# A change to a kernel

A Trainium2 kernel in raw Bass. Each change is traced through the code before it is run; then its result is given, and at the end why.

## The inputs

The reference program's inputs, by name, type and shape:

~~~text
x: float32 [2, 256, 64, 64]
L0_conv_gn_weight: float32 [256]
L0_conv_gn_bias: float32 [256]
L0_conv_qkv_weight: float32 [768, 256]
L0_conv_qkv_bias: float32 [768]
L0_conv_proj_weight: float32 [256, 256]
L0_conv_proj_bias: float32 [256]
L1_conv_gamma0: float32 [256]
L1_conv_beta0: float32 [256]
L1_conv_w0: float32 [256, 256, 3, 3]
L1_conv_gamma1: float32 [256]
L1_conv_beta1: float32 [256]
L1_conv_w1: float32 [256, 256, 3, 3]
~~~

## The kernel

This version passes the check below. Parts that the changes do not touch are left out, as marked.

~~~python
from contextlib import ExitStack
import numpy as np
import concourse.bass as bass
from concourse import mybir
ALU = mybir.AluOpType
ACT = mybir.ActivationFunctionType
F32 = mybir.dt.float32
F16 = mybir.dt.float16
AX = mybir.AxisListType
RMAX = bass.bass_isa.ReduceOp.max
P = 128
B, C, H, W = 2, 256, 64, 64
CB = C // P
HEADS = 4
HD = C // HEADS
GROUPS = 32
N = H * W
TB = 512
NB = N // TB
# ... lines 20 to 26 stand in the diff
CT = CR * W
BLOCKS = H // CR
EPS = 1e-5
GN_EPS = BN_EPS = EPS
SHIFT = 32768.0
RANGE = 4096.0
GN_MAX = float(np.sqrt(C // GROUPS * N))
BN_MAX = float(np.sqrt(B * N))
# ... lines 35 to 41 stand in the diff
XO = 4
# ... lines 43 to 49 stand in the diff
HALF_AT = KT - 4
ROWS_AT = KT - 2
def units_of(qb, kt):
    at = (qb + 1) * UNITS + kt + LEAD
    return [(at // UNITS, at % UNITS)] if at < NB * UNITS else []
def values_after(first, kt):
    if first:
        return [0] if kt == LAG - 1 else [kt - LAG] if kt > LAG else []
    if kt == LAG:
        return []
    return [kt - LAG] if kt < LAG else [kt - LAG - 1] if kt < KT - 1 else [kt - LAG - 1, kt - LAG]
def first_units(kb):
    return [(0, t * NB + kb) for t in range(QT)]
# ... lines 63 to 73 left out
def out_slot(n):
    return (n + 2) % XO
def out_stores(b, n):
    return 16 * (1 + b * (NB // XO) + n // XO)
def residual_load(b, n):
    return b * PER_BATCH + 2 * (NB - XS) + n
def unit_places():
    order = list(STAGE_UNITS)
    for qb in range(NB):
        for kt in range(KT):
            order += units_of(qb, kt)
    return {unit: i for i, unit in enumerate(order)}
# ... lines 86 to 92 stand in the diff
PS = TB // NP
SPLIT_AT = 16
LAST_BANKS = (5, 1, 2, 0)
def score_bank(it, kt, h):
    if it % NB == NB - 1:
        return LAST_BANKS[(2 * kt + h) % 4]
    return (2 * (it % NB * KT + kt) + h) % 3
def banks_free(it, kt):
    def user(i):
        return score_bank(it // NB * NB + i // (2 * KT), i // 2 % KT, i % 2)
    i = 2 * (it % NB * KT + kt)
    wanted = (user(i), user(i + 1))
    before = [j + 1 for j in range(max(i - 8, 0), i) if user(j) in wanted]
    return 2 * KT * (it // NB * NB) + max(before) if before else 0
def halves(it):
    return LAST_HALVES if it % NB == NB - 1 else DVE_HALVES
def sums_left(it):
# ... lines 110 to 115 stand in the diff
    x1_d = nc.dram_tensor("x1_scratch", (B, CB, P, N), F32, kind="Internal").ap()
    with ExitStack() as top:
        def sem(name):
            return top.enter_context(nc.semaphore(name))
        def sb(stack, name, shape, dt=F32):
            return stack.enter_context(nc.sbuf_tensor(name, shape, dt))
        ps = top.enter_context(nc.psum_tensor("ps", [P, 8, TB], F32))
        ps_s = ps[:, 0:4, :].rearrange("p (s h) n -> p s h n", s=2)
        ps_max = ps[:, 4:6, :]
# ... lines 125 to 127 left out
        const = sb(top, "const", [P, NCONST])
# ... lines 129 to 133 left out
        y_tile = sb(top, "y_tile", [P, 2, CB, TB])
# ... lines 135 to 144 left out
        xt = sb(top, "xt", [P, 2, CB, TB])
        x_used = sem("x_used")
        x_in = [sem("x_in0"), sem("x_in1")]
        y_out = [sem(f"y_out{s}") for s in range(XO)]
# ... lines 149 to 153 left out
        g.ps, g.ps_s, g.ps_max, g.ps_o, g.ps_misc, g.par, g.const = ps, ps_s, ps_max, ps_o, ps_misc, par, const
        g.signs0, g.wf, g.wsum, g.y_tile, g.wmid, g.wmid_step = signs0, wf, wsum, y_tile, wmid, wmid_step
        g.y_out, g.w_staged, g.wf_in, g.sign_done, g.wsum_ready = y_out, w_staged, wf_in, sign_done, wsum_ready
# ... lines 157 to 160 left out
        with ExitStack() as first:
            g.own = [slice(0, HD), slice(HD, P)]
            g.shift = sb(first, "shift", [P, P], F16)
            g.m_rows = sb(first, "m_rows", [P, 2, TB], F16)
            g.wst = sb(first, "wst", [P, CB, 3, P])
            g.y32 = sb(first, "y32", [P, 2, 2, TB])
            g.xn = sb(first, "xn", [P, XS, CB, TB])
# ... lines 168 to 171 left out
def middle_weights(nc, pool, g, signs, wmid, l, c):
# ... lines 173 to 176 left out
    nc.gpsimd.tensor_tensor(minus, g0, g2, ALU.add).then_inc(g.wmid_step, 1)
    pool.wait_ge(g.wmid_step, base + 1)
    nc.gpsimd.tensor_tensor(plus, minus, g1, ALU.add).then_inc(g.wmid_step, 1)
    pool.wait_ge(g.wmid_step, base + 2)
    nc.gpsimd.tensor_tensor(minus, minus, g1, ALU.subtract).then_inc(g.wmid_step, 1)
# ... lines 182 to 188 left out
def prologue(nc, x, qkv_t, proj_t, w0_t, par_d, const_d, g):
    par, const, ones = g.par, g.const, g.ones
    with ExitStack() as ctx:
        def sem(name):
            return ctx.enter_context(nc.semaphore(name))
        def sb(name, shape, dt=F32):
            return ctx.enter_context(nc.sbuf_tensor(name, shape, dt))
# ... lines 196 to 223 left out
        def _(sp):
            for i in range(B * CB):
                sp.dma_start(xf[:, i, :], x[i // CB, i % CB]).then_inc(xf_in[i], 16)
            for s in range(XS):
                sp.dma_start(g.xn[:, s], x[0, :, :, s * TB:(s + 1) * TB].rearrange("c p n -> p c n")).then_inc(
                    g.xn_in[s], 16)
                if s == 1:
                    sp.dma_start(g.wst[:].rearrange("p c j o -> p (c j o)"), qkv_t[0]).then_inc(g.w_staged, 16)
            sp.dma_start(g.wf[:], w0_t[0]).then_inc(g.wf_in, 16)
        @block.scalar
        def _(act):
# ... lines 235 to 238 left out
            act.dma_start(const[:], const_d).then_inc(const_in, 16)
# ... lines 240 to 246 left out
        def _(pool):
# ... lines 248 to 252 left out
            for h in range(2):
                s0 = g.own[h].start
                nc.gpsimd.memset(g.shift[s0:s0 + QT, :], SHIFT).then_inc(pool_set, 1)
# ... lines 256 to 259 left out
        def _(pe):
# ... lines 261 to 276 left out
            mm(g.ps[:, 1, 0:2 * B * CB], const[:, GAVG:GAVG + P], mv[:].rearrange("p a b -> p (a b)"),
               start=True, stop=True).then_inc(gmean_mm, 1)
            pe.wait_ge(dev_ready, 1)
            mm(g.ps[:, 2, 0:B * CB], const[:, GAVG:GAVG + P], dev[:], start=True, stop=True).then_inc(gdev_mm, 1)
            pe.sem_inc(g.pv_done, 1)
        @block.vector
        def _(dve):
# ... lines 284 to 291 left out
            step(v.scalar_tensor_tensor(out=xnb[:], in0=apar[:, GW:GW + 2], scalar=GN_MAX, in1=apar[:, GB:GB + 2],
                                        op0=ALU.mult, op1=ALU.add))
# ... lines 294 to 298 left out
            step(v.scalar_tensor_tensor(out=cbound[:], in0=bn[:, :, 0, :], scalar=BN_MAX, in1=bn[:, :, 1, :],
                                        op0=ALU.mult, op1=ALU.add))
            def stats(i):
                dve.wait_ge(xf_in[i], 16)
                for n in range(NB):
                    last = v.bn_stats(gn_st[:, i, n, :], xf[:, i, n * TB:(n + 1) * TB])
# ... lines 305 to 310 left out
            step(v.tensor_tensor(qkb[:], g.ps_misc[:, 0:4], apar[:, QKVB:QKVB + 4], ALU.add))
            step(v.tensor_tensor(g.proj_bias[:], g.ps_misc[:, 4:6], par[:, PB:PB + 2], ALU.add))
# ... lines 313 to 316 left out
            step(v.tensor_tensor(tmp[:], mv[:, :, 0], mvg[:, :, 0], ALU.subtract))
# ... lines 318 to 322 left out
            step(v.tensor_scalar(g.exp_scale[:], g.bound[:, 0:1], g.bound[:, 1:2], 1.0 / (RANGE * RANGE * HD ** 0.5),
# ... lines 324 to 330 left out
            v.scalar_tensor_tensor(out=var[:], in0=g.ps[:, 2, 0:B * CB], scalar=GN_EPS, in1=mvg[:, :, 1],
                                   op0=ALU.add, op1=ALU.add).then_inc(var_ready, 1)
            dve.wait_ge(std_ready, 1)
            step(v.reciprocal(var[:], std[:]))
            for b in range(B):
                s = slice(b * CB, (b + 1) * CB)
                step(v.tensor_tensor(g.gn_a[:, s], var[:, s], par[:, GW:GW + 2], ALU.mult))
                step(v.tensor_tensor(tmp[:, s], mvg[:, s, 0], g.gn_a[:, s], ALU.mult))
                step(v.tensor_tensor(g.gn_b[:, s], par[:, GB:GB + 2], tmp[:, s], ALU.subtract))
                step(v.tensor_tensor(g.gn_a[:, s], g.gn_a[:, s], rx[:], ALU.mult))
                step(v.tensor_tensor(g.gn_b[:, s], g.gn_b[:, s], rx[:], ALU.mult))
            dve.sem_inc(g.x_used, 2)
def attention(nc, x, qkv_t, w0_t, x1_d, g):
    xt, y32, wst = g.xt, g.y32, g.wst
# ... lines 345 to 351 stand in the diff
        def sb(name, shape, dt=F32):
            return ctx.enter_context(nc.sbuf_tensor(name, shape, dt))
        w_hi, w_lo = (sb(n, [P, CB, 2, P], F16) for n in ("w_hi", "w_lo"))
        x_hi, x_lo = (sb(n, [P, HS, CB, TB], F16) for n in ("x_hi", "x_lo"))
        k_hi, k_lo, q_hi, q_lo = (sb(n, [P, N], F16) for n in ("k_hi", "k_lo", "q_hi", "q_lo"))
# ... lines 357 to 363 stand in the diff
        m_max = sb("m_max", [P, 2 * QT])
        m_neg = sb("m_neg", [P, 2 * QT], F16)
        ident16 = sb("ident16", [P, P], F16)
        max_pair = [g.ps_max, g.ps[:, 6:8, :]]
        o_upper = g.ps[:, 3, :]
        def acc_dve(it):
            return g.ps[:, 4, :] if it % NB == NB - 1 else g.ps_misc
        xn_ready = [sem(f"xn_ready{c}") for c in range(CB)]
        w_scaled, w_hi_ready, w_lo_ready = sem("w_scaled"), sem("w_hi_ready"), sem("w_lo_ready")
# ... lines 373 to 381 left out
        tot_ready = sem("tot_ready")
# ... lines 383 to 385 left out
        half_copied = sem("half_copied")
# ... lines 387 to 398 left out
        def cols(i, n=TB):
            return bass.ds(i * n, n)
        @block.sync
        def _(sp):
            def load(b, n, i):
                sp.wait_ge(g.x_used, i + 1)
                sp.dma_start(xt[:, n % 2], x[b, :, :, n * TB:(n + 1) * TB].rearrange("c p n -> p c n")).then_inc(
                    g.x_in[n % 2], 16)
            def store(b, n):
                sp.wait_ge(x1_ready, (b * NB + n + 3) * CB)
                sp.dma_start(x1_d[b, :, :, n * TB:(n + 1) * TB].rearrange("c p n -> p c n"), x1t[out_slot(n)]).then_inc(
                    g.y_out[out_slot(n)], 16)
            for b in range(B):
                for hp in range(2):
# ... lines 413 to 415 left out
                    if pair < B * 2 - 1:
                        sp.wait_ge(v_done, (pair + 1) * NB)
                        sp.dma_start(wst[:].rearrange("p c j o -> p (c j o)"),
                                     qkv_t[1 - hp]).then_inc(g.w_staged, 16)
                        for s in range(XS):
                            sp.dma_start(xn[:, s], x[(pair + 1) // 2, :, :, s * TB:(s + 1) * TB].rearrange(
# ... lines 422 to 429 left out
        def _(pool):
            def split_q(it0, kb):
# ... lines 432 to 435 left out
                nc.gpsimd.tensor_tensor(q_lo[:, cols(kb)], y32[:, kb % 2, 0], q_hi[:, cols(kb)],
                                        ALU.subtract).then_inc(qlo_done, 1)
            def split_k(it0, kb):
# ... lines 439 to 442 left out
                nc.gpsimd.tensor_tensor(k_lo[:, cols(kb)], y32[:, kb % 2, 1], k_hi[:, cols(kb)],
                                        ALU.subtract).then_inc(klo_done, 1)
            def normalize_input(b, hp, n):
# ... lines 446 to 449 left out
                nc.gpsimd.tensor_scalar(xn[:, n % XS, c], xt[:, n % 2, c], g.gn_a[:, b * CB + c:b * CB + c + 1],
                                        g.gn_b[:, b * CB + c:b * CB + c + 1],
                                        ALU.mult, ALU.add).then_inc(xn_ready[c], 1)
# ... lines 453 to 456 left out
            def split_x(it0, n):
                pool.wait_ge(x_hi_ready, (it0 + n + 1) * CB)
                pool.wait_ge(x_lo_ready, (it0 + n) * CB)
                nc.gpsimd.tensor_tensor(x_lo[:, n % HS], xn[:, n % XS], x_hi[:, n % HS],
                                        ALU.subtract).then_inc(x_lo_ready, CB)
            def sums(it):
                acc = acc_pool[:, it % 2]
                for kt in range(KT):
                    n = it * KT + kt
                    pool.wait_ge(exp_done, 2 * (n + 1))
                    tile = prob[:, n % PBUF]
                    if kt == 0:
                        continue
                    if kt == 1:
                        if it >= 2:
                            pool.wait_ge(sum_ready, it - 1)
                        nc.gpsimd.tensor_tensor(acc, prob[:, (n - 1) % PBUF], tile, ALU.add).then_inc(pool_add, 2)
                        continue
                    pool.wait_ge(pool_add, n)
                    part = slice(TB, 2 * TB) if kt in halves(it) else slice(0, 2 * TB)
# ... lines 477 to 483 stand in the diff
                for hp in range(2):
                    pair = b * 2 + hp
                    it0 = pair * NB
                    for step in range(NB):
                        if step == 0:
                            for n in range(2):
                                split_k(it0, n)
                                split_q(it0, n)
                        if step + HS < NB:
# ... lines 493 to 504 left out
        def _(act):
# ... lines 506 to 515 left out
            def copy_v(it0, kb):
                act.wait_ge(v_done, it0 + kb + 1)
                nc.scalar.activation(vals[:, kb * QT:(kb + 1) * QT, :],
                                     g.ps[:, 2 + kb % 2].rearrange("p (t d) -> p t d", t=QT),
                                     ACT.Copy).then_inc(v_copied, 1)
            def softmax(it, first, last, weights_after, input_after):
                for kt in range(KT):
                    n = it * KT + kt
                    act.wait_ge(s_ready, n + 1)
                    if n >= PBUF:
                        old = n - PBUF
# ... lines 527 to 530 left out
                    for h in range(2):
                        nc.scalar.activation(prob[:, n % PBUF, h * TB:(h + 1) * TB], g.ps[:, score_bank(it, kt, h)],
                                             ACT.Exp, scale=g.exp_scale[:]).then_inc(exp_done, 1)
                    if kt == OUTPUT_AT and not first:
# ... lines 535 to 542 left out
                            split_weights(weights_after)
                    if input_after and kt % 2 == 0:
                        if 0 <= i < XS * CB:
                            normalize(input_after, i // CB, i % CB)
                        elif 0 <= i < (XS + HS) * CB:
                            split_part(input_after, i // CB - XS, i % CB)
                if last:
                    copy_half(it)
                    copy_output(it)
            def copy_half(it):
# ... lines 553 to 559 stand in the diff
                nc.scalar.activation(o_raw[:], g.ps_o, ACT.Copy).then_inc(o_copied, 1)
            def scale_weights(pair, c, j):
                act.wait_ge(g.w_staged, 16 * (pair + 1))
                nc.scalar.activation(wst[:, c, j], wst[:, c, j], ACT.Copy,
                                     scale=g.wscale[:, j, c:c + 1]).then_inc(w_scaled, 1)
            def split_weights(pair):
                act.wait_ge(w_scaled, 3 * CB * (pair + 1))
                nc.scalar.activation(w_hi[:], wst[:, :, 0:2, :], ACT.Copy).then_inc(w_hi_ready, 1)
            def normalize(pair, n, c):
                i = pair // 2 * CB + c
# ... lines 570 to 579 left out
            def split_x(pair, n):
# ... lines 581 to 585 left out
                nc.scalar.activation(x_hi[:, n % HS], xn[:, n % XS], ACT.Copy).then_inc(x_hi_ready, CB)
            def split_part(pair, n, c):
                act.wait_ge(xn_ready[c], pair * NB + n + 1)
                nc.scalar.activation(x_hi[:, n % HS, c], xn[:, n % XS, c], ACT.Copy).then_inc(x_hi_ready, 1)
            act.sem_inc(o_copied, 1)
            nc.scalar.activation(ident16[:], ident, ACT.Copy).then_inc(ident_ready, 1)
# ... lines 592 to 599 left out
            for b in range(B):
                for hp in range(2):
# ... lines 602 to 604 left out
                    for s in range(2, XO):
                        act.wait_ge(g.y_out[s], 16 * (1 + b * (NB // XO)))
# ... lines 607 to 630 left out
        def _(pe):
# ... lines 632 to 651 left out
            def project_v(b, it0, kb):
# ... lines 653 to 657 left out
                for t in range(QT):
# ... lines 659 to 662 left out
            def first_maxima(it0, units):
                for unit in units:
                    i = PLACE[unit]
                    if i == 0 and it0:
                        pe.wait_ge(half_copied, it0)
                    if i == 1:
                        pe.wait_ge(o_copied, it0 + 1)
                        pe.wait_ge(norm_done, it0 * NP + (0 if it0 // NB % 2 else NP))
# ... lines 671 to 674 left out
            def maximum(it0, unit, into):
                block, u = unit
                t, kb = u // NB, u % NB
                for h in range(2):
                    last = mm(into[:, h], q_hi[own[h], block * TB + t * P:block * TB + (t + 1) * P],
                              k_hi[own[h], kb * TB:(kb + 1) * TB], start=True, stop=True)
                last.then_inc(mx_ready, 1)
            def maxima_of(it0, units):
                for unit in units:
# ... lines 684 to 686 left out
                    for h in range(2):
                        for side in own:
                            first = block * TB + t * P + side.start
                            last = mm(g.ps_max[side, h], q_hi[own[h], first:first + HD],
                                      k_hi[own[h], kb * TB:(kb + 1) * TB], start=True, stop=True)
                    last.then_inc(mx_ready, 1)
            def max_rows(it, into):
                pe.wait_ge(ident_ready, 1)
                pe.wait_ge(m_neg_ready, it + 1)
                for h in range(2):
                    last = mm(into[h * HD:h * HD + QT, 0:P], m_neg[:, h * QT:(h + 1) * QT], ident16[:],
                              start=True, stop=True)
                last.then_inc(m_rows_ready, 1)
            def column_sums(it):
                pe.wait_ge(tot_ready, it + 1)
                for h in range(2):
                    last = mm(g.ps_misc[own[h], :], g.ones[:, 0:HD], acc_pool[:, it % 2, h * TB:(h + 1) * TB],
                              start=True, stop=True)
                last.then_inc(sum_ready, 1)
            def values(n):
                pe.wait_ge(exp_done, 2 * (n + 1))
                kt = n % KT
                for keys, into in ((own[0], g.ps_o), (own[1], o_upper)):
                    for h in range(2):
                        last = mm(into[own[h], :], vals[keys, kt, own[h]], prob[keys, n % PBUF, h * TB:(h + 1) * TB],
                                  start=(kt == 0), stop=(kt == KT - 1))
                last.then_inc(g.pv_done, 1)
            def scores(it, qb, kt):
                if banks_free(it, kt):
                    pe.wait_ge(exp_done, banks_free(it, kt))
                for k, q in ((k_hi, q_hi), (k_lo, q_hi), (k_hi, q_lo)):
                    for h in range(2):
                        for side in own:
                            first = kt * P + side.start
                            mm(g.ps[side, score_bank(it, kt, h)], k[own[h], first:first + HD], q[own[h], cols(qb)],
# ... lines 722 to 729 left out
            def query_block(it, qb):
                first, last = qb == 0, qb == NB - 1
                it0 = it - qb
                for kt in range(KT):
                    scores(it, qb, kt)
                    maxima_of(it0, units_of(qb, kt))
                    if kt == ROWS_AT and not last:
                        pe.wait_ge(half_copied, it + 1)
                        max_rows(it + 1, g.ps_misc)
                    if kt == SUMS_AT and sums_left(it):
                        column_sums(it - 1)
                    for old in values_after(first, kt):
                        if old == 0 and first:
# ... lines 743 to 747 left out
                if last:
                    for old in range(KT - LAG, KT):
                        values(it * KT + old)
            def output_projection(b, n2, s, later):
                pe.wait_ge(norm_done, b * (2 * NB * NP) + (2 * NB - later + 1) * NP)
                pe.wait_ge(x1_ready, (b * NB + n2 * 2 + s + 1) * CB)
                if s:
                    pe.wait_ge(o_summed, (b + 1) * 2 * NB)
                for m in range(CB):
                    for c in range(CB):
                        last = mm(g.ps_s[:, s, m], g.proj_w[:, c, m * P:(m + 1) * P],
                                  o_all[:, c, cols(n2 * 2 + s)], start=(c == 0), stop=(c == CB - 1))
                last.then_inc(out_ready, 1)
            for b in range(0, B):
                for hp in range(0, 2):
# ... lines 763 to 775 left out
                            project_q(it0, step + 2)
                            first_maxima(it0, visit_units(step, 3))
                        if step == NB - 1:
                            pe.wait_ge(v_copied, 2 + it0 + step)
                            max_rows(it0, g.ps[:, STAGE_ROWS])
                        project_v(b, it0, step)
                        first_maxima(it0, visit_units(step, 4))
                    pe.wait_ge(klo_done, 2 + it0 + NB)
                    pe.wait_ge(qlo_done, 2 + it0 + NB)
# ... lines 785 to 795 stand in the diff
        def _(dve):
            v = nc.vector
            dve.sem_inc(v_copied, 2)
            dve.sem_inc(norm_done, NP)
            dve.sem_inc(mx_used, 1)
            dve.sem_inc(x1_ready, 2 * CB)
            dve.sem_inc(x1_used, 2 * CB)
            for s in range(XO):
                dve.sem_inc(g.y_out[s], 16)
# ... lines 805 to 817 left out
            def split_weights(pair):
                dve.wait_ge(w_hi_ready, pair + 1)
                v.tensor_tensor(w_lo[:], wst[:, :, 0:2, :], w_hi[:], ALU.subtract).then_inc(w_lo_ready, 1)
# ... lines 821 to 823 left out
            def split_part(pair, n, c):
                dve.wait_ge(x_hi_ready, (pair * NB + n) * CB + c + 1)
                dve.wait_ge(x_lo_ready, (pair * NB + n) * CB + c)
                v.tensor_tensor(x_lo[:, n % HS, c], xn[:, n % XS, c], x_hi[:, n % HS, c],
                                ALU.subtract).then_inc(x_lo_ready, 1)
# ... lines 829 to 839 left out
            def write_max_rows(it, slot, source):
                dve.wait_ge(m_rows_ready, it + 1)
                v.tensor_tensor(m_rows[:, slot].rearrange("p (a n) -> p a n", a=QT),
                                source[:, 0:P].unsqueeze(1).to_broadcast([P, QT, P]),
                                mask, ALU.mult).then_inc(m_rows_done, 1)
            def invert(it, part):
                if part == 0:
                    dve.wait_ge(sum_ready, it + 1)
                c = slice(part * PS, (part + 1) * PS)
                v.reciprocal(g.ps_misc[:, c], g.ps_misc[:, c]).then_inc(rec_ready, 1)
            def normalize(it, part):
                if part == 0:
# ... lines 852 to 854 left out
                c = slice(part * PS, (part + 1) * PS)
                dve.wait_ge(rec_ready, it * NP + (part + 1))
                v.tensor_tensor(o_all[:, hp, qb * TB + part * PS:qb * TB + (part + 1) * PS], o_raw[:, c],
                                g.ps_misc[:, c], ALU.mult).then_inc(norm_done, 1)
            def divide(it, part):
                if part:
                    normalize(it, part - 1)
                invert(it, part)
                if part == NP - 1:
                    normalize(it, part)
            def add_half(it, kt):
# ... lines 866 to 869 left out
                tile, acc = prob[:, (it * KT + kt) % PBUF, 0:TB], acc_dve(it)
                if kt == halves(it)[0]:
                    if sums_left(it) and it % NB != NB - 1:
                        dve.wait_ge(norm_done, (it + 1) * NP)
                    v.tensor_copy(acc, tile).then_inc(dve_add, 1)
                else:
                    dve.wait_ge(dve_add, done - 1)
                    v.tensor_tensor(acc, acc, tile, ALU.add).then_inc(dve_add, 1)
            def add_upper(it):
                dve.wait_ge(o_copied, it + 2)
                v.tensor_tensor(o_raw[:], o_raw[:], o_upper, ALU.add).then_inc(o_summed, 1)
            def query_block(it, qb):
                first, last = qb == 0, qb == NB - 1
                it0 = it - qb
                for kt in range(KT):
                    if kt == LAG and not first:
# ... lines 886 to 891 left out
                    if kt in DIVIDE_AT and sums_left(it):
                        divide(it - 1, DIVIDE_AT[kt])
# ... lines 894 to 899 left out
                        if 0 < i <= HS * CB:
                            split_part((it + 1) // NB, (i - 1) // CB, (i - 1) % CB)
                if last:
                    add_half(it, KT - 1)
                    add_upper(it)
            def residual(b, n2, s):
                n = n2 * 2 + s
                nn = b * NB + n
                dve.wait_ge(out_ready, nn + 1)
# ... lines 909 to 914 stand in the diff
                                           op0=ALU.add, op1=ALU.add).then_inc(x1_ready, 1)
                dve.wait_ge(x1_ready, (nn + 3) * CB)
                dve.sem_inc(g.x_used, 1)
            def statistics(b, n2, s):
                n = n2 * 2 + s
                nn = b * NB + n
                for m in range(CB):
                    v.bn_stats(g.bn_st[:, m, nn, :],
                               x1t[out_slot(n)][:, m]).then_inc(x1_used, 1)
            scale_weights(0)
            split_weights(0)
            for n in range(HS):
                split_x(0, n)
            for b in range(B):
                for hp in range(2):
                    it0 = (b * 2 + hp) * NB
                    first_maxima(it0, FIRST_UNITS)
                    negate_max(it0)
                    first_maxima(it0, AHEAD[0:1])
                    write_max_rows(it0, 0, g.ps[:, STAGE_ROWS])
# ... lines 935 to 947 stand in the diff
            return ctx.enter_context(nc.semaphore(name))
        def sb(name, shape, dt=F32):
            return ctx.enter_context(nc.sbuf_tensor(name, shape, dt))
        rows = sb("rows", [P, 2, CB, CR + 2, W])
        comb = sb("comb", [P, CB, 4, CR // 2, W])
        parts = sb("parts", [P, 2, CB, 2, 4, CR // 2, PW], F16)
        hid = sb("hid", [P, CB, B, N])
        signs1 = sb("signs1", [P, CB, TAPS, C], F16)
        wmid = (g.wmid, sb("wmid1", [P, CB, 2, 3, C], F16))
        half1 = sb("half1", [P, CB, TB])
        mid = sb("mid", [P, CB, 2, TB])
# ... lines 959 to 968 left out
        res = [t[:].rearrange("p a c n -> p (a c n)").rearrange("p (m n) -> p m n", m=CB) for t in (g.xt, g.y_tile)]
# ... lines 970 to 974 left out
        rows_in = [[sem(f"rows_in{s}{c}") for c in range(CB)] for s in range(2)]
        relu_done = sem("relu_done")
        zero_rows = sem("zero_rows")
        comb_done = sem("comb_done")
        hi_done, lo_done = sem("hi_done"), sem("lo_done")
        conv_ready = sem("conv_ready")
        half_done = sem("half_done")
        mid_done = sem("mid_done")
        conv_evac = sem("conv_evac")
# ... lines 984 to 989 stand in the diff
            return b, q, max(q * CR - 1, 0), min((q + 1) * CR + 1, H)
        def slot_rows(k):
            b, q, first, end = where(k)
            return slice(first - (q * CR - 1), end - (q * CR - 1))
        @block.sync
        def _(sp):
            def load_rows(k):
                b, q, first, end = where(k)
                if k >= 2:
                    sp.wait_ge(comb_done, (k - 1) * CB * 4)
                for c in range(CB):
                    sp.dma_start(rows[:, k % 2, c, slot_rows(k), :].rearrange("p r w -> p (r w)"),
                                 x1_d[b, c, :, first * W:end * W]).then_inc(rows_in[k % 2][c], 16)
            def load_weights(c):
                sp.wait_ge(g.wsum_ready, CB + c)
                sp.dma_start(g.wf[:], w1_t[c]).then_inc(g.wf_in, 16)
            def load_residual(k):
                b, q, _, _ = where(k)
                sp.dma_start(res[k % 2], x1_d[b, :, :, q * CT:(q + 1) * CT].rearrange("c p n -> p c n")).then_inc(
                    res_in[k % 2], 16)
            for b in range(B):
                for s in range(2):
                    sp.wait_ge(g.y_out[s], 16 + 16 * (b + 1) * NB // XO)
                for s in range(2, XO):
                    sp.wait_ge(g.y_out[s], 16 + 16 * B * NB // XO)
                for q in range(BLOCKS):
                    load_rows(b * BLOCKS + q)
                    if q == 1:
                        load_weights(b)
            for k in range(2):
# ... lines 1020 to 1025 stand in the diff
                if k + 2 < B * BLOCKS:
# ... lines 1027 to 1033 stand in the diff
            nc.gpsimd.memset(edges[:, :, 0:1], 0.0).then_inc(border, 1)
            nc.gpsimd.memset(edges[:, :, PW - 1:PW], 0.0).then_inc(border, 1)
            for c in range(CB):
                middle_weights(nc, pool, g, signs1, wmid[1], 1, c)
# ... lines 1038 to 1044 stand in the diff
        @block.scalar
        def _(act):
            def relu(l, k, blocks=range(CB)):
                b, q, first, end = where(k)
                dst = rows[:, k % 2, :, slot_rows(k), :]
                for c in blocks:
                    if l == 0:
                        act.wait_ge(rows_in[k % 2][c], 16 * (k // 2 + 1))
                    else:
                        act.wait_ge(comb_done, (k - 1) * CB * 4)
                    src = dst[:, c] if l == 0 else hid[:, c, b, first * W:end * W].rearrange("p (r w) -> p r w", w=W)
                    nc.scalar.activation(dst[:, c], src, ACT.Relu, bias=bn_b[:, l, c:c + 1],
# ... lines 1057 to 1071 stand in the diff
            for l in range(2):
                act.wait_ge(bvar_ready, l + 1)
                nc.scalar.activation(bstd[:], bvar[:], ACT.Sqrt).then_inc(bstd_ready, 1)
                act.wait_ge(bn_ready, l + 1)
                k0, k1 = l * B * BLOCKS, (l + 1) * B * BLOCKS
                for c in range(CB):
                    relu(l, k0, [c])
                    split_hi(k0, [c])
                for k in range(k0, k1 + 1):
# ... lines 1081 to 1088 left out
                    if l == 0 and k % BLOCKS == 2:
                        sign_weights(nc, act, g, signs1, 1, k // BLOCKS)
        @block.tensor
        def _(pe):
            def weights(l, c, pos, dx):
                if pos in (1, 2):
                    return wmid[l][:, c, pos - 1, dx]
                return signs[l][:, c, (0 if pos == 0 else 6) + dx]
            def products(l, k2, s):
                k = k2 * 2 + s + l * B * BLOCKS
                for m in range(CB):
                    pe.wait_ge(conv_evac, k * CB + (m + 1))
                    if m:
# ... lines 1102 to 1116 stand in the diff
                pe.wait_ge(conv_evac, CB + l * B * BLOCKS * CB)
                for c in range(CB):
                    last = nc.tensor.matmul(g.ps[:, 7, 0:1], g.ones[:], g.wsum[:, l, c:c + 1],
                                            start=(c == 0), stop=(c == CB - 1))
                last.then_inc(wsum_mm, 1)
                if l == 0:
                    pe.wait_ge(border, 2)
                with pe.Fori(0, B * BLOCKS // 2) as k2:
                    for s in range(2):
                        products(l, k2, s)
        @block.vector
        def _(dve):
# ... lines 1129 to 1134 left out
            def batch_norm(l):
# ... lines 1136 to 1138 left out
                v.tensor_scalar(bvar[:], bmv[:, :, 1], BN_EPS, None, ALU.add).then_inc(bvar_ready, 1)
# ... lines 1140 to 1142 left out
                step(v.tensor_scalar(bn_a[:, l, :], btmp[:], g.fscale[:, 2 + l:3 + l], None, ALU.mult))
                step(v.tensor_tensor(brs[:], bmv[:, :, 0], btmp[:], ALU.mult))
                step(v.tensor_tensor(btmp[:], par[:, col + 2:col + 4], brs[:], ALU.subtract))
                v.tensor_scalar(bn_b[:, l, :], btmp[:], g.fscale[:, 2 + l:3 + l], None, ALU.mult).then_inc(bn_ready, 1)
            def layer_scale(l):
                dve.wait_ge(wsum_mm, l + 1)
                step(v.tensor_scalar(wmean[:], g.ps[:, 7, 0:1], 1.0 / (C * C * TAPS * RANGE), None, ALU.mult))
                step(v.tensor_tensor(cs[:, l, 0:1], wmean[:], g.bound[:, 2 + l:3 + l], ALU.mult))
                for i, f in ((1, 0.5), (2, -0.5), (3, -1.0)):
# ... lines 1152 to 1159 stand in the diff
                first = k % (B * BLOCKS) == 0
                b, q, _, _ = where(k)
                slot = rows[:, k % 2]
                edge = 0 if q == 0 else CR + 1 if q == BLOCKS - 1 else None
                if edge is not None:
                    if k >= 2:
                        dve.wait_ge(comb_done, (k - 1) * CB * 4)
                    v.memset(slot[:, :, edge, :], 0.0).then_inc(zero_rows, 1)
                    dve.wait_ge(zero_rows, 2 * (k // BLOCKS) + (1 if q == 0 else 2))
                for c in range(CB):
                    dve.wait_ge(relu_done, k * CB + c + 1)
# ... lines 1171 to 1187 stand in the diff
                        last = v.scalar_tensor_tensor(out=mid[:, m, i], in0=g.ps[:, 4 * m + 2, :],
                                                      scalar=cs[:, l, 1 + i:2 + i], in1=half1[:, m],
                                                      op0=ALU.mult, op1=ALU.add)
# ... lines 1191 to 1202 stand in the diff
                            v.bn_stats(g.bn_st[:, m, b * NB + n, :],
                                       hid[:, m, b, n * TB:(n + 1) * TB]).then_inc(stats_done, 1)
            dve.sem_inc(mid_done, CB)
            for s in range(2, XO):
                dve.wait_ge(g.y_out[s], 16 + 16 * B * NB // XO)
            for l in range(2):
                if l:
                    dve.wait_ge(stats_done, B * NB * CB)
                batch_norm(l)
                k0, k1 = l * B * BLOCKS, (l + 1) * B * BLOCKS
                for k in range(k0, k1 + 1):
                    if k < k1:
                        combine(k)
                    if k == k0:
                        layer_scale(l)
                    else:
                        evacuate(l, k - 1)
def constants():
    c = np.zeros((P, NCONST), np.float32)
    c[:, IDENT:IDENT + P] = np.eye(P)
# ... lines 1223 to 1229 stand in the diff
def kernel(**inputs):
    import concourse.bacc as bacc
    from concourse.bass_utils import run_bass_kernel_spmd
    a = {k: np.asarray(v) for k, v in inputs.items()}
    arrays = {
        "x": np.ascontiguousarray(a["x"].reshape(B, CB, P, N)),
        "qkv_t": np.ascontiguousarray(
            a["L0_conv_qkv_weight"].reshape(3, 2, P, CB, P).transpose(1, 4, 3, 0, 2).reshape(2, P, CB * 3 * P)),
        "proj_t": np.ascontiguousarray(a["L0_conv_proj_weight"].T.reshape(CB, P, C)),
# ... lines 1239 to 1242 left out
        "const": constants(),
# ... lines 1244 to 1250 left out
~~~

## The check

Each version is built for the chip and then run in the instruction-level simulator with its race detector on. The run must end, and the outputs must be finite and agree with the reference within bounds. A version can fail by a data race, a semaphore race, a deadlock, NaN or inf, wrong values, a read of memory that it has not written, or a refusal by the build. The simulator fills memory that was never written with NaN and refuses most reads of bytes that still belong to an earlier tile.

## Change 1, to the kernel above

~~~diff
--- before.py
+++ after.py
@@ -20,7 +20,7 @@
 KT = N // P
 QT = TB // P
 UNITS = QT * NB
-PBUF = 6
+PBUF = 7
 TAPS = 9
 PW = W + 2
 CR = 2 * TB // W
@@ -35,7 +35,7 @@
 GW, GB, QKVB, PB, BN0, BN1 = 0, 2, 4, 10, 12, 16
 NPAR = 20
 IDENT, GAVG, MASK = 0, P, 2 * P
-NCONST = 2 * P + TB
+NCONST = 2 * P + QT
 BLOCKS_A = 2 * B * NB
 XS = 4
 HS = 3
@@ -43,7 +43,7 @@
 XRANGE = 64.0
 PER_BATCH = 2 * (NB - XS) + NB
 LEAD = 3
-LAG = 3
+LAG = 4
 SUMS_AT = LAG
 OUTPUT_AT = LAG - 1
 NEGATE_AT = KT - 1 - LEAD
@@ -86,7 +86,7 @@
 PLACE = unit_places()
 PAIR_UNITS = NB * UNITS
 assert len(PLACE) == PAIR_UNITS
-DVE_HALVES = [12, 13, 14, 16, 17, 18, 20, 21, 22, 23, 24, 25, 26]
+DVE_HALVES = list(range(13, 27))
 LAST_HALVES = list(range(2, KT))
 NP = 8
 DIVIDE_AT = {LAG + 1 + part: part for part in range(NP)}
@@ -110,6 +110,8 @@
     return it % (2 * NB) != 0
 def halves_until(it, kt):
     return sum(len(halves(i)) for i in range(it)) + sum(t <= kt for t in halves(it))
+ORDER = (1, 2, 0, 3)
+COMBINE = {0: (0, 2, ALU.subtract), 1: (1, 2, ALU.add), 2: (2, 1, ALU.subtract), 3: (1, 3, ALU.subtract)}
 class Shared:
     pass
 def build(nc, x, qkv_t, proj_t, w0_t, w1_t, par_d, const_d, out):
@@ -345,7 +347,7 @@
     x1t = [g.y_tile[:, 0], g.y_tile[:, 1], y32[:, 0], y32[:, 1]]
     own, xn, shift, m_rows = g.own, g.xn, g.shift, g.m_rows
     ident = g.const[:, IDENT:IDENT + P]
-    mask = g.const[:, MASK:MASK + TB].rearrange("p (a n) -> p a n", a=QT)
+    mask = g.const[:, MASK:MASK + QT].unsqueeze(2).to_broadcast([P, QT, P])
     with ExitStack() as ctx:
         def sem(name):
             return ctx.enter_context(nc.semaphore(name))
@@ -357,7 +359,7 @@
         vals = sb("vals", [P, KT, P])
         prob = sb("prob", [P, PBUF, 2 * TB])
         acc_pool = sb("acc_pool", [P, 2, 2 * TB])
-        half_sum = sb("half_sum", [P, TB])
+        half_sum = g.y_tile[:, 1, CB - 1]
         o_raw = sb("o_raw", [P, TB])
         o_all = sb("o_all", [P, CB, N])
         m_part = sb("m_part", [P, 2, 2, UNITS])
@@ -477,7 +479,7 @@
                     nc.gpsimd.tensor_tensor(acc[:, part], acc[:, part], tile[:, part], ALU.add).then_inc(pool_add, 1)
                 pool.wait_ge(pool_add, (it + 1) * KT)
                 pool.wait_ge(half_copied, it + 1)
-                nc.gpsimd.tensor_tensor(acc[:, 0:TB], acc[:, 0:TB], half_sum[:], ALU.add).then_inc(tot_ready, 1)
+                nc.gpsimd.tensor_tensor(acc[:, 0:TB], acc[:, 0:TB], half_sum, ALU.add).then_inc(tot_ready, 1)
             pool.sem_inc(qlo_done, 2)
             pool.sem_inc(klo_done, 2)
             for b in range(B):
@@ -553,7 +555,8 @@
                 act.wait_ge(dve_add, halves_until(it, KT - 1))
                 if it:
                     act.wait_ge(tot_ready, it)
-                nc.scalar.activation(half_sum[:], acc_dve(it), ACT.Copy).then_inc(half_copied, 1)
+                act.wait_ge(g.y_out[1], 16 + 16 * (it // (2 * NB)) * (NB // 2))
+                nc.scalar.activation(half_sum, acc_dve(it), ACT.Copy).then_inc(half_copied, 1)
             def copy_output(it):
                 act.wait_ge(g.pv_done, 1 + (it + 1) * KT)
                 act.wait_ge(norm_done, (it + 1) * NP)
@@ -785,11 +788,10 @@
                     pe.wait_ge(v_copied, 2 + it0 + NB)
                     for qb in range(NB):
                         query_block(it0 + qb, qb)
+                column_sums(b * 2 * NB + 2 * NB - 1)
                 for n2 in range(0, NB // 2 - 1):
                     for s in range(2):
                         output_projection(b, n2, s, 1)
-                    if n2 == 0:
-                        column_sums(b * 2 * NB + 2 * NB - 1)
                 output_projection(b, NB // 2 - 1, 0, 1)
                 output_projection(b, NB // 2 - 1, 1, 0)
         @block.vector
@@ -909,6 +911,8 @@
                 dve.wait_ge(g.x_in[s], 16 * (residual_load(b, n2 * 2 + s) // 2 + 1))
                 dve.wait_ge(g.y_out[out_slot(n)], out_stores(b, n))
                 dve.wait_ge(x1_used, max(nn - XO + 3, 2) * CB)
+                if s:
+                    dve.wait_ge(tot_ready, (b + 1) * 2 * NB)
                 for m in range(CB):
                     v.scalar_tensor_tensor(out=x1t[out_slot(n)][:, m], in0=g.ps_s[:, s, m],
                                            scalar=g.proj_bias[:, m:m + 1], in1=xt[:, s, m],
@@ -935,13 +939,15 @@
                     first_maxima(it0, AHEAD[1:])
                     for qb in range(NB):
                         query_block(it0 + qb, qb)
+                it = (b + 1) * 2 * NB - 1
+                for part in range(NP // 2):
+                    divide(it, part)
                 for n2 in range(NB // 2):
-                    if n2 == 1:
-                        for part in range(NP):
-                            divide((b + 1) * 2 * NB - 1, part)
                     for s in range(2):
                         residual(b, n2, s)
                         statistics(b, n2, s)
+                        if n2 < NP // 4:
+                            divide(it, NP // 2 + n2 * 2 + s)
 def convolutions(nc, x1_d, w1_t, out, g):
     with ExitStack() as ctx:
         def sem(name):
@@ -984,6 +990,7 @@
         stats_done = sem("stats_done")
         res_in, res_out = [[sem(f"{name}{s}") for s in range(2)] for name in ("res_in", "res_out")]
         res_done = sem("res_done")
+        last_done, last_out = sem("last_done"), sem("last_out")
         block = ctx.enter_context(nc.Block())
         def where(k):
             b, q = k // BLOCKS % B, k % BLOCKS
@@ -1020,6 +1027,14 @@
                 load_residual(k)
             for k in range(B * BLOCKS):
                 b, q, _, _ = where(k)
+                if k == B * BLOCKS - 1:
+                    for m in range(CB):
+                        if m < CB - 1:
+                            sp.wait_ge(res_done, k * CB + m + 1)
+                        else:
+                            sp.wait_ge(last_done, 1)
+                        sp.dma_start(out[b, m, :, q * CT:(q + 1) * CT], res[k % 2][:, m]).then_inc(last_out, 16)
+                    continue
                 sp.wait_ge(res_done, (k + 1) * CB)
                 sp.dma_start(out[b, :, :, q * CT:(q + 1) * CT].rearrange("c p n -> p c n"), res[k % 2]).then_inc(
                     res_out[k % 2], 16)
@@ -1027,7 +1042,8 @@
                     sp.wait_ge(res_out[k % 2], 16 * (k // 2 + 1))
                     load_residual(k + 2)
             for s in range(2):
-                sp.wait_ge(res_out[s], 16 * B * BLOCKS // 2)
+                sp.wait_ge(res_out[s], 16 * (B * BLOCKS // 2 - s))
+            sp.wait_ge(last_out, 16 * CB)
         @block.gpsimd
         def _(pool):
             edges = parts[:].rearrange("p s c h k r w -> p (s c h k r) w")
@@ -1038,7 +1054,7 @@
             for k in range(B * BLOCKS):
                 b, q, _, _ = where(k)
                 pool.wait_ge(res_in[k % 2], 16 * (k // 2 + 1))
-                for m in range(CB):
+                for m in range(CB if k < B * BLOCKS - 1 else CB - 1):
                     pool.wait_ge(conv_evac, CB + (B * BLOCKS + k) * CB + m + 1)
                     nc.gpsimd.tensor_tensor(res[k % 2][:, m], res[k % 2][:, m], hid[:, m, b, q * CT:(q + 1) * CT],
                                             ALU.add).then_inc(res_done, 1)
@@ -1057,15 +1073,15 @@
                                          scale=bn_a[:, l, c:c + 1]).then_inc(relu_done, 1)
             def split_hi(k, blocks=range(CB)):
                 if k >= 2:
-                    act.wait_ge(conv_ready, (k - 1) * CB)
+                    act.wait_ge(conv_ready, (k - 1) * CB * 4)
                 for c in blocks:
-                    for pos in range(4):
-                        act.wait_ge(comb_done, (k * CB + c) * 4 + pos + 1)
+                    for i, pos in enumerate(ORDER):
+                        act.wait_ge(comb_done, (k * CB + c) * 4 + i + 1)
                         nc.scalar.activation(parts[:, k % 2, c, 0, pos, :, 1:W + 1], comb[:, c, pos],
                                              ACT.Copy).then_inc(hi_done, 1)
             def half(l, k):
                 for m in range(CB):
-                    act.wait_ge(conv_ready, k * CB + m + 1)
+                    act.wait_ge(conv_ready, (k * CB + m) * 4 + 1)
                     act.wait_ge(mid_done, k * CB + m + 1)
                     nc.scalar.activation(half1[:, m], g.ps[:, 4 * m + 1, :], ACT.Copy,
                                          scale=cs[:, l, 1:2]).then_inc(half_done, 1)
@@ -1102,15 +1118,16 @@
                         pe.wait_ge(scale_ready, l + 1)
                     for c in range(CB):
                         pe.wait_ge(wmid_step, (l * CB + c + 1) * 3)
-                        for pos in range(4):
-                            pe.wait_ge(lo_done, k * (CB * 4) + (c * 4 + pos + 1))
+                        for i, pos in enumerate(ORDER):
+                            pe.wait_ge(lo_done, k * (CB * 4) + (c * 4 + i + 1))
                             for dx in range(3):
                                 for h in range(2):
                                     last = nc.tensor.matmul(
                                         g.ps[:, 4 * m + pos, :], weights(l, c, pos, dx)[:, m * P:(m + 1) * P],
                                         parts[:, s, c, h, pos, :, dx:dx + W],
                                         start=(c + dx + h == 0), stop=(c == CB - 1 and dx == 2 and h == 1))
-                    last.then_inc(conv_ready, 1)
+                            if c == CB - 1:
+                                last.then_inc(conv_ready, 1)
             pe.sem_inc(conv_evac, CB)
             for l in range(2):
                 pe.wait_ge(g.wsum_ready, (l + 1) * CB)
@@ -1152,8 +1169,9 @@
                     last = v.tensor_scalar(cs[:, l, i:i + 1], cs[:, l, 0:1], f, None, ALU.mult)
                 last.then_inc(scale_ready, 1)
                 dve.wait_ge(scale_ready, l + 1)
-            def lo_part(k, c, pos):
-                dve.wait_ge(hi_done, (k * CB + c) * 4 + pos + 1)
+            def lo_part(k, c, i):
+                dve.wait_ge(hi_done, (k * CB + c) * 4 + i + 1)
+                pos = ORDER[i]
                 hi, lo = (parts[:, k % 2, c, h, pos, :, 1:W + 1] for h in range(2))
                 v.tensor_tensor(lo, comb[:, c, pos], hi, ALU.subtract).then_inc(lo_done, 1)
             def combine(k):
@@ -1171,17 +1189,18 @@
                     if k:
                         dve.wait_ge(lo_done, ((k - 1) * CB + c + 1) * 4)
                     r = [slot[:, c, i:i + CR - 1:2, :] for i in range(4)]
-                    for pos, (i, j, op) in enumerate(((0, 2, ALU.subtract), (1, 2, ALU.add), (2, 1, ALU.subtract),
-                                                      (1, 3, ALU.subtract))):
-                        v.tensor_tensor(comb[:, c, pos], r[i], r[j], op).then_inc(comb_done, 1)
-                        if first and pos:
-                            lo_part(k, c, pos - 1)
-                    for pos in range(3 if first else 0, 4):
-                        lo_part(k, c, pos)
+                    for i, pos in enumerate(ORDER):
+                        one, other, op = COMBINE[pos]
+                        v.tensor_tensor(comb[:, c, pos], r[one], r[other], op).then_inc(comb_done, 1)
+                        if first and i:
+                            lo_part(k, c, i - 1)
+                    for i in range(3 if first else 0, 4):
+                        lo_part(k, c, i)
             def evacuate(l, k):
                 b, q, _, _ = where(k)
                 for m in range(CB):
                     dve.wait_ge(half_done, k * CB + m + 1)
+                    dve.wait_ge(conv_ready, (k * CB + m) * 4 + 2)
                     prod = g.ps[:, 4 * m:4 * m + 4, :].rearrange("p k (r w) -> p k r w", w=W)
                     dst = hid[:, m, b, q * CT:(q + 1) * CT].rearrange("p (r t w) -> p t r w", t=2, w=W)
                     for i in range(2):
@@ -1191,12 +1210,17 @@
                     last.then_inc(mid_done, 1)
                     dve.wait_ge(mid_done, (k + 1) * CB + m + 1)
                     for i in range(2):
+                        dve.wait_ge(conv_ready, (k * CB + m) * 4 + 3 + i)
                         last = v.scalar_tensor_tensor(out=dst[:, i], in0=prod[:, 3 * i],
                                                       scalar=cs[:, l, 3 * i:3 * i + 1],
                                                       in1=mid[:, m, i].rearrange("p (r w) -> p r w", w=W),
                                                       op0=ALU.mult, op1=ALU.add)
                     last.then_inc(conv_evac, 1)
                     dve.wait_ge(conv_evac, (k + 1) * CB + m + 1)
+                    if k == 2 * B * BLOCKS - 1 and m == CB - 1:
+                        r = res[(B * BLOCKS - 1) % 2]
+                        dve.wait_ge(res_in[(B * BLOCKS - 1) % 2], 16 * (B * BLOCKS // 2))
+                        v.tensor_tensor(r[:, m], r[:, m], hid[:, m, b, q * CT:(q + 1) * CT], ALU.add).then_inc(last_done, 1)
                     if l == 0:
                         for j in range(2):
                             n = q * 2 + j
@@ -1223,7 +1247,7 @@
     size = C // GROUPS
     c[:, GAVG:GAVG + P] = np.kron(np.eye(P // size), np.ones((size, size))) / size
     for t in range(QT):
-        c[[t, HD + t], MASK + t * P:MASK + (t + 1) * P] = 1.0
+        c[[t, HD + t], MASK + t] = 1.0
     return c
 def columns(*vectors):
     return np.ascontiguousarray(np.concatenate([np.asarray(v).reshape(-1, P) for v in vectors]).T)
~~~

### Trace

1. Hunks in order.
 - `PBUF` 6 to 7; `NCONST` loses TB-QT columns; `LAG` 3 to 4, moving `SUMS_AT`, `OUTPUT_AT`, `DIVIDE_AT`; `DVE_HALVES` becomes 13..26.
 - `ORDER` and `COMBINE` are new; `mask` becomes a broadcast of QT columns.
 - `half_sum` becomes `g.y_tile[:, 1, CB - 1]`; `copy_half` gains a wait on `g.y_out[1]`.
 - `column_sums` of a batch's last block moves before the projections; `residual` gains a `tot_ready` wait; the final `divide` parts move.
 - The last output store splits by m, with `last_done` and `last_out`.
 - Convolution positions run in `ORDER`, and `conv_ready` counts 4 per m.

2. Constants: N=4096, TB=512, NB=8, KT=32, QT=4, XO=4. `values_after` with LAG 4, first block: kt 3 gives 0, kt 5 gives 1, kt 31 gives 27, and the last LAG tiles 28..31 follow. Other blocks: kt 0..3 give -4..-1, kt 4 none, kt 5 gives 0, kt 30 gives 25, kt 31 gives 26 and 27. Every tile appears once. With seven slots, exp n needs values n-7, which is issued before scores of n. The lag stays inside the ring.

3. Space. `prob` adds 4096 B per partition, `half_sum` frees 2048 and `const` frees 508*4 = 2032. The net is +16 B while attention is allocated. Many allocations are left out, so no total can be formed, and the growth is small.

4. Mask. `c[[t, HD + t], MASK + t] = 1.0` puts one per row and t; the broadcast view [P, QT, P] has the shape of the old one. The values match the earlier `MASK + t*P` runs. It is an SBUF input with step 0 on the free axis, and dim 0 still steps the partitions.

5. Aliased bytes. `x1t[1]` is `g.y_tile[:, 1]`, so `half_sum` is the m=1 half of output slot 1. `out_slot(n) = (n + 2) % 4` equals 1 for n=3 and n=7. Can `residual` overwrite it before Pool reads it? For n=3, s=1, and DVE now waits `tot_ready >= (b+1)*16`, which Pool raises with the last add reading `half_sum`. That orders write after read.

6. Other direction: can ACT write `half_sum` while batch 0's slot 1 is still being stored? The closing line is `act.wait_ge(g.y_out[1], 16 + 16 * (it // (2 * NB)) * (NB // 2))`. By hand:
 - it=0..15: 16 + 0 = 16. DVE supplies 16 with `dve.sem_inc(g.y_out[s], 16)`. Passes.
 - it=16: 16 + 16*1*4 = 80.
 What has `y_out[1]` reached then? `store` increments `g.y_out[out_slot(n)]` by 16. Batch 0 sends slot 1 only n=3 and n=7, hence 16 + 32 = 48.

7. Cross-check of the count. `out_stores(b, n) = 16 * (1 + b * (NB // XO) + n // XO)` gives 16*(1+2+0) = 48 for b=1, n=3: two stores per batch and slot. ACT's own `16 * (1 + b * (NB // XO))` for slots 2 and 3 gives 48 at b=1. The convolutions' `16 + 16 * (b + 1) * NB // XO` gives 48 after batch 0 and 80 only after batch 1. The new wait uses NB//2 = 4 where the slot receives NB//XO = 2, so 80 is the total after all of batch 1.

8. Can 80 arrive while ACT stands at it=16? The missing 32 come from stores of b=1, n=3 and n=7. `store` waits on `x1_ready` at (8+3+3)*2 = 28 for n=3, raised by `residual`. That waits `out_ready`, raised by PE's `output_projection` after all query blocks of batch 1. In block 16 PE reaches kt == ROWS_AT and executes `pe.wait_ge(half_copied, it + 1)`, namely 17. `half_copied` 17 is raised only by ACT's copy behind the wait for 80. The loop is ACT(y_out[1]) to SP store to DVE residual to PE to ACT(half_copied). It is closed on every schedule. Pool also waits `half_copied` 17 for `tot_ready`.

9. Is block 16's copy possibly skipped? `half_copied` counts once per it in Pool's `it + 1` and PE's `it + 1`, so `copy_half` must run for it=16. The exact printed call site is omitted, but these counts need it.

10. Moved column sums in batch 0. `column_sums(15)` waits `tot_ready` 16, from Pool after ACT's copy of block 15 (threshold 16, met). DVE divides parts 0..3, then one part after each of the first four residuals, 4..7. The last projection waits `norm_done` 128 + 8 = 136, reached with all eight parts. The others wait 128, reached by block 14. No cycle here, so batch 0 gets through to block 16.

11. Convolution counts. PE increments `conv_ready` in ORDER 1, 2, 0, 3 for each m. `half` reads bank 4m+1 after +1, the middle reads 4m+2 after +2, and the final pair reads 4m+0 after +3 and 4m+3 after +4. `split_hi` waits for 8(k-1), all products of k-2. `comb_done`, `hi_done` and `lo_done` all use the index in ORDER. These agree.

12. Output tail. Pool skips m=1 of k=7; DVE adds it after `res_in` and its own `conv_evac`, then raises `last_done`. SP waits `res_done` 15 for m=0 and `last_done` 1 for m=1. `res_out[1]` gets 16*3, and `last_out` ends at 32. Consistent.

13. Weighing. The aliasing is guarded in both directions, but the ACT guard at it=16 demands 80 where only 48 can exist before ACT proceeds. No earlier certain fault shows in batch 0. The forecast is that the second batch stops in its first query block, with ACT, PE, Pool, DVE and SP all waiting.

Verdict before the run: it deadlocks (chance of passing: 3 in 100).

### Result

The version deadlocked.

~~~text
DeadlockException: Deadlock detected!
simulate(): machine quiescent with 53 timeline(s) still parked — deadlock:
  core 0 I-2291: parked on SemWait { wait: SyncWait { sync_type: semaphore, id: 156, ant_name: Some("exp_done"), wait_mode: sem_ge_imm, wait_value: Some(1084), wait_reg: None }, receive_overhead_ns: 8 }
  core 0 I-25935: parked on SemWait { wait: SyncWait { sync_type: semaphore, id: 156, ant_name: Some("exp_done"), wait_mode: sem_ge_imm, wait_value: Some(1083), wait_reg: None }, receive_overhead_ns: 29 }
~~~

## Trying a fix

Steps 6 to 8 found it. ACT parks in block 16 with `exp_done` at 1082, likely at HALF_AT = 28, on `g.y_out[1]` >= 80 against 48 reachable. Hence the printed waits: 1084 is Pool's for n = 541, 1083 is PE's `banks_free(16, 30)`.

~~~diff
--- before.py
+++ after.py
@@ -556,5 +556,5 @@
                 if it:
                     act.wait_ge(tot_ready, it)
-                act.wait_ge(g.y_out[1], 16 + 16 * (it // (2 * NB)) * (NB // 2))
+                act.wait_ge(g.y_out[1], 16 + 16 * (it // (2 * NB)) * (NB // XO))
                 nc.scalar.activation(half_sum, acc_dve(it), ACT.Copy).then_inc(half_copied, 1)
             def copy_output(it):
~~~

Blocks 16 to 31 now wait for 48, the seed of 16 plus the stores of n = 3 and n = 7, so both stores have read slot 1 before ACT overwrites it. Later stores of batch 1 come after `residual` has waited on `tot_ready`, so their increments follow these waits. No space or other count changes. The remaining risk is a second fault in batch 1's end or in the reordered convolutions, which have not run yet. Chance of passing: 88 in 100.

The patched version passed the check.

The pass confirms that 48 is reachable and that the reused slot is ordered in the simulator; the patched version was not run on a chip. The patch cures the fault and gives up no part of the change: the wait still covers both batch 0 stores of slot 1. The message names no engine, so giving 1084 to Pool and 1083 to PE is likely, not shown. The call site at `HALF_AT` is a guess at left-out lines. No single hunk is proven alone.

## Why change 1 failed

The rule comes from the code: a threshold must be reachable by increments that do not depend on anything the waiter does after the wait. Before the change `half_sum` was a tensor of its own, so `copy_half` needed no wait for a store. The Trainium skill's page on debugging hangs lists unsatisfiable semaphore waits as a cause, so a chip would hang too (not run).

The trace in hindsight. Steps 6 and 7 and the cycle of step 8 decided it. One detail of step 8 is false: "PE reaches kt == ROWS_AT and executes `pe.wait_ge(half_copied, it + 1)`". At kt = 30 `scores` comes first and waits for an exp that ACT has not issued, so PE likely parks there and does not reach that wait. The cycle holds by either edge. Step 9 rested on a left-out call site; the message supports a call after the exps of kt = 28. The pass of the patched version settles in the simulator the doubts about the mask, the reused slot, `conv_ready` and the output tail.

To carry over. When a scratch buffer is moved onto a slot of a store ring and a wait is added for the slot's stores, count the increments that slot receives per batch (here NB // XO) at the first trip of the second batch, and check that none of the increments it asks for depends on work the waiting engine does after the wait.
